# A change to a kernel

A Trainium2 kernel in raw Bass. Each change is traced through the code before it is run; then its result is given, and at the end why.

## The inputs

From the reference program:

~~~python
kernel_name = 'mk_seq_preln_d1_jaxref_r4_3fe075'
~~~

The reference program's inputs, by name, type and shape:

~~~text
L0_attn_inputs: float32 [16, 512, 256]
L0_attn_W_qkv: float32 [256, 4096]
L0_attn_W_out: float32 [2048, 256]
L0_ffn_U1: float32 [256, 64]
L0_ffn_V1: float32 [64, 1024]
L0_ffn_b1: float32 [1024]
L0_ffn_U2: float32 [1024, 64]
L0_ffn_V2: float32 [64, 256]
L0_ffn_b2: float32 [256]
~~~

## The kernel

This version passes the check below. Parts that the changes do not touch are left out, as marked.

~~~python
from contextlib import ExitStack
import concourse.bass as bass
from concourse import mybir
F32 = mybir.dt.float32
F16 = mybir.dt.float16
BF16 = mybir.dt.bfloat16
ALU = mybir.AluOpType
ACT = mybir.ActivationFunctionType
P = 128
D = 256
DC = D // P
S = 512
T = S // P
HD = 64
KV = 16
QD = 2 * KV * HD
KD = KV * HD
FF = 1024
FC = FF // P
RANK = 64
RING = 8
SEG = 5
# ... lines 23 to 25 left out
EPS = 1e-5
W_SCALE, WO_SCALE, FFN_SCALE = 16.0, 32.0, 8.0
# ... lines 28 to 40 left out
OUT_RING, OUT_GROUP, OUT_LAG, OUT_SEG = 8, 4, 12, 4
# ... lines 42 to 49 left out
def mask_count(i, s, n):
    return i.value() * len(POOL_MASKS) + POOL_MASKS.index((s, n)) + 1 - len([m for m in POOL_MASKS if m[0] < ATT])
ST1_AT = {(4 + t, 2): t for t in range(T)}
AG1_AT = {(4 + t, 3): t for t in range(T)}
VE1_AT, RS1_AT, NMR1_AT = (7, 4), (8, 2), (8, 4)
LN1_AT = {(9 + t, 3): t for t in range(T)}
RSTD2_AT = {(9 + t, 0): t for t in range(T)}
LN2_AT = {(9 + t, 2): t for t in range(T)}
LN2_T_AT = {(9 + t, 3): t for t in range(T)}
U1_AT = {(9 + t, 4): t for t in range(T)}
# ... lines 60 to 68 stand in the diff
    return divmod(SEG * s + n - lag, SEG)
def q_segment(s):
    return 2 if s % 2 or s == 0 else 1
def q_lag(s):
    return 1
def k_lag(s):
    return 1
# ... lines 76 to 79 left out
def projection_order():
    uses = []
    for s in range(KV):
        for n in range(SEG):
            if (s, n) in H_PAIRS:
                uses += [("h", 2 * H_PAIRS[s, n]), ("h", 2 * H_PAIRS[s, n] + 1)]
# ... lines 86 to 102 left out
                uses.append(("p", U1_AT[s, n]))
            if (s, n) == Y_AT:
                uses += [("y", 0), ("y", 1)]
            if (s, n) in U2_PAIRS:
                uses.append(("u", U2_PAIRS[s, n]))
    return uses
BANKS = 3
# ... lines 110 to 118 stand in the diff
    def __add__(self, n):
        return Count(self.i, self.regs, self.times, self.plus + n)
    __radd__ = __add__
    def __sub__(self, n):
        return self + -n
    def __mul__(self, n):
        return Count(self.i, self.regs, self.times * n, self.plus * n)
    __rmul__ = __mul__
    def __gt__(self, n):
        return bool(self.regs) or self.value() > n
    def value(self):
        return self.i * self.times + self.plus
def out_use(s):
    return (s - OUT_LAG) % KV // OUT_GROUP, (s - OUT_LAG) % KV % OUT_GROUP
# ... lines 133 to 135 left out
def out_in(mode, s):
    return mode in (FIRST, MID) if s >= OUT_LAG else mode in (MID, LAST)
# ... lines 138 to 141 left out
def layer(nc, x, w_qkv, w_out, u1, v1, b1, u2, v2, b2, k_aug, q_aug, ident_d, ident_b_d, causal_d, out):
    B = x.shape[0]
    ctx = ExitStack()
    with ctx:
# ... lines 146 to 149 left out
        def sem(name):
            return ctx.enter_context(nc.semaphore(name))
        wqkv = [sb(f"wqkv_{p}", [P, DC, QD + 2 * KD], F16) for p in ("hi", "lo")]
        wo = [sb(f"wo_{p}", [P, KV, D], F16) for p in ("hi", "lo")]
        u1s = [sb(f"u1_{p}", [P, DC, RANK], F16) for p in ("hi", "lo")]
        v1s = [sb(f"v1_{p}", [P, FF], F16) for p in ("hi", "lo")]
        v2s = [sb(f"v2_{p}", [P, D], F16) for p in ("hi", "lo")]
        u2s = sb("u2_hi_lo", [P, FC, 2 * RANK], F16)
        b1c = sb("b1_cols", [P, FC], F32)
        b2b = sb("b2_rows", [P, D], F32)
        ident = sb("ident", [P, P], F32)
        ident_b = sb("ident_bf16", [P, P], BF16)
        causal = sb("causal", [P, S], BF16)
        nhalf = sb("nhalf", [P, T], F32)
        qab = sb("q_operands", [P, 2, RING, 2, S], F16)
        qa, qb = qab[:, 0, :, :, :], qab[:, 1, :, :, :]
        qs = [sb(f"q_pair_{p}", [P, 2, S], F16) for p in ("hi", "lo")]
        ks = [sb(f"k_pair_{p}", [P, S], F16) for p in ("hi", "lo")]
        ka = sb("k_lo_hi", [P, RING, S], F16)
        kb = sb("k_hi_aug", [P, RING, S], F16)
        v_hi = sb("v_hi_one", [P, T, KV, HD + 1], F16)
        v_lo = sb("v_lo", [P, T, KV, HD], F16)
        p_f = sb("p_f32", [P, SEG, 512], F32)
# ... lines 173 to 183 left out
        xnt = [sb(f"xn_t_{p}", [P, DC, S], F16) for p in ("hi", "lo")]
        bst = sb("bn_stats", [P, T, 6], F32)
        agg = sb("bn_aggr", [P, T, 2], F32)
        veps = sb("var_eps", [P, T], F32)
        rstd = sb("rstd", [P, T], F32)
        nmr = sb("neg_mean_rstd", [P, T], F32)
        xacc = sb("x_acc", [P, T, D], F32)
        x2 = sb("x2_rows", [P, T, D], F32)
        bst2 = sb("bn_stats2", [P, T, 6], F32)
        agg2 = sb("bn_aggr2", [P, T, 2], F32)
        veps2 = sb("var_eps2", [P, T], F32)
        rstd2 = sb("rstd2", [P, T], F32)
        x2nt = [sb(f"x2n_t_{p}", [P, DC, P], F16) for p in ("hi", "lo")]
        pp = sb("ffn_p_hi_lo", [P, S], F16)
        h_f = sb("h_f32", [P, 2, S], F32)
        q_sum = sb("ffn_q_sum", [P, S], F32)
# ... lines 200 to 202 left out
        qf_hi, qf_lo = h_hi[:, 0, :], h_lo[:, 0, :]
        score_bank = [psum("scores0"), psum("scores1")]
        max_bank = [psum("max_scores0"), psum("max_scores1")]
        o_bank = psum("o_acc")
        proj_bank = [psum(f"proj{b}") for b in range(BANKS)]
        w_in = [sem(f"w_in{n}") for n in range(len(W_ORDER))]
        wo_in, small_in = [sem("wo_in0"), sem("wo_in1")], sem("small_in")
        ident_in, const_in, nhalf_set, set_done = sem("ident_in"), sem("const_in"), sem("nhalf_set"), sem("set_done")
        w_hi, wo_hi, small_hi, ones_set = sem("w_hi"), sem("wo_hi"), sem("small_hi"), sem("ones_set")
        w_lo, w_lo_pool, wo_lo = sem("w_lo"), sem("w_lo_pool"), sem("wo_lo")
        qaug_in = [sem(f"qaug_in{r}") for r in range(RING)]
        zeroed, x_in, k_rows = sem("zeroed"), sem("x_in"), sem("k_rows_set")
        xres_in, y_out = [sem(f"xres_in{t}") for t in range(T)], sem("y_out")
        qdup_in = [sem(f"qdup_in{r}") for r in range(RING)]
        kdup_in = [sem(f"kdup_in{r}") for r in range(RING // 2)]
        kaug_in = [sem(f"kaug_in{r}") for r in range(RING // 2)]
        m_in = [sem("m_in0"), sem("m_in1")]
        ot_in = [sem("ot_in0"), sem("ot_in1")]
        pe_scores, pe_max, pe_av, pe_m = sem("pe_scores"), sem("pe_max"), sem("pe_av"), sem("pe_m")
        pe_ln1, pe_ln2, pe_q, pe_k, pe_v = sem("pe_ln1"), sem("pe_ln2"), sem("pe_q"), sem("pe_k"), sem("pe_v")
        pe_op, pe_pp, pe_h, pe_u2, pe_y = sem("pe_op"), sem("pe_pp"), sem("pe_h"), sem("pe_u2"), sem("pe_y")
        hi_q, hi_k, hi_v, hi_o, hi_m = sem("hi_q"), sem("hi_k"), sem("hi_v"), sem("hi_o"), sem("hi_m")
# ... lines 225 to 230 stand in the diff
        lo_ln1, lo_ln2, lo_pp, lo_qf = sem("lo_ln1"), sem("lo_ln2"), sem("lo_pp"), sem("lo_qf")
        recip_done, o_done, y_done, b2_done = sem("recip_done"), sem("o_done"), sem("y_done"), sem("b2_done")
        st1, ag1, ve1, rs1, xn_done = sem("ln1_stats"), sem("ln1_aggr"), sem("ln1_veps"), sem("ln1_rstd"), sem("ln1_done")
        nm1 = sem("ln1_neg_mean_rstd")
        acc_done, st2, ag2, ve2, rs2, x2n_done = sem("acc_done"), sem("ln2_stats"), sem("ln2_aggr"), sem("ln2_veps"), sem("ln2_rstd"), sem("ln2_done")
        gate = sem("gate")
        block = ctx.enter_context(nc.Block())
# ... lines 238 to 240 left out
        def w_cols(part):
            return slice(W_ORDER[part] * W_COLS, (W_ORDER[part] + 1) * W_COLS)
        def w_low_done(part):
            return (w_lo, part + 1) if part < DVE_PARTS else (w_lo_pool, part - DVE_PARTS + 1)
        def at(count):
            if not isinstance(count, Count):
                return count
            if not count.regs:
                return count.value()
            if not count.plus:
                return count.regs[count.times]
            count.regs["eng"].reg_add(count.regs["target"], count.regs[count.times], count.plus)
            return count.regs["target"]
        def max_place(s, n):
            return max_bank[(SEG * s + n) % 2], 2
        def iterations(name, eng, body):
            body(Count(0), FIRST)
# ... lines 258 to 280 stand in the diff
            return proj_bank[PROJ["out", s]]
        def x_src(b):
            return x[b].rearrange("(t p) d -> p t d", p=P)
        @block.sync
        def _(sp):
            sp.sem_inc(y_out, FREE)
            sp.dma_start(xt[:, :, :], x_src(0)).then_inc(x_in, 16)
            sp.dma_start(ident[:, :], ident_d).then_inc(ident_in, 16)
            for part in range(len(W_ORDER)):
                for c in range(DC):
                    sp.dma_start(staged_w(c, part), w_qkv[c * P:(c + 1) * P, w_cols(part)]).then_inc(w_in[part], 16)
                if part == DVE_PARTS - 1:
                    sp.dma_start(causal[:, :], causal_d).then_inc(const_in, 16)
                    sp.dma_start(ident_b[:, :], ident_b_d).then_inc(const_in, 16)
                    sp.dma_start(b1c[:, :], b1).then_inc(const_in, 16)
                    sp.dma_start(b2b[:, :], b2.rearrange("(o d) -> o d", o=1).to_broadcast([P, D])).then_inc(const_in, 16)
            def load_small():
                small = p_hi[:, :, :].rearrange("p a b -> p (a b)").bitcast(F32)
                for r in range(2):
                    rows = slice(r * RANK, (r + 1) * RANK)
# ... lines 301 to 314 left out
            def body(i, mode):
                for s in steps(mode):
# ... lines 317 to 347 left out
                    if mode in (FIRST, MID):
# ... lines 349 to 355 left out
                        for h in range(2):
                            mine = qs[0][h * HD:(h + 1) * HD, s % 2, :]
                            sp.dma_start(qab[0:HD, :, r, h, :], mine.unsqueeze(1).to_broadcast([HD, 2, S])).then_inc(qdup_in[r], 16)
                        sp.wait_ge(lo_q, at(g + 1))
                        for h in range(2):
                            sp.dma_start(qa[HD:P, r, h, :], qs[1][h * HD:(h + 1) * HD, s % 2, :]).then_inc(qdup_in[r], 16)
                    if s in range(OUT_LAG - 2, OUT_LAG + 2) and mode in (FIRST, MID):
                        t = s - (OUT_LAG - 2)
                        if 16 * i + t - 3 > 0:
                            sp.wait_ge(acc_done, at(16 * i + t - 3))
                        sp.dma_start(xacc[:, t, :], x_src(i.value())[:, t, :]).then_inc(xres_in[t], 16)
                    if mode == FIRST and s == 2:
                        load_small()
                    if mode == FIRST and s in (3, 4):
                        load_wo(s - 3)
                    if s == X_LOAD and mode in (FIRST, MID):
                        sp.wait_ge(pe_ln1, at(2 * (i + 1)))
                        sp.dma_start(xt[:, :, :], x_src((i + 1).value() % B)).then_inc(x_in, 16)
                    if s == STORE_AT and ffn_in(i, s):
                        done = ffn_batch(i, s)
# ... lines 376 to 382 stand in the diff
            pe.sem_inc(pe_pp, FREE)
            pe.sem_inc(pe_h, FREE)
            pe.sem_inc(pe_ln2, FREE)
            pe.sem_inc(pe_y, FREE)
            def mm(out_ap, lhs, rhs, start, stop):
                return nc.tensor.matmul(out_ap, lhs, rhs, start=start, stop=stop, skip_group_check=True)
            def split_mm(out_ap, lhs, rhs, first=True, last=True):
                mm(out_ap, lhs[1], rhs[0], first, False)
                mm(out_ap, lhs[0], rhs[1], False, False)
                return mm(out_ap, lhs[0], rhs[0], False, last)
            pe.wait_ge(ident_in, 16)
            def transpose_x(b, pair):
                bank = proj_bank[PROJ["x", pair]]
                if pair == 0:
                    pe.wait_ge(xn_done, at(T * (b + 1)))
                for c in range(DC):
                    for t in range(2):
                        col = (c * 2 + t) * P
                        last = nc.tensor.transpose(bank[:, col:col + P], xt[:, 2 * pair + t, c * P:(c + 1) * P], ident[:, :])
# ... lines 402 to 404 left out
            proj_free = {PROJ["x", pair]: (lo_ln1, pair + 1) for pair in range(2)}
            def body(i, mode):
                def next_proj(use, semaphore, count):
                    b = PROJ[use]
                    if b in proj_free:
                        read, times = proj_free[b]
                        pe.wait_ge(read, at(times))
                    proj_free[b] = (semaphore, count)
                    return proj_bank[b]
                def scores(s, n):
# ... lines 415 to 422 left out
                    bank = score_bank[(SEG * s + n) % 2]
                    for h, kt, off, width in SCORE_BLOCKS[n]:
# ... lines 425 to 429 left out
                        last = mm(o, kb[:, r, keys], qb[:, r, h, kt * P:S], False, True)
# ... lines 431 to 479 left out
                def project(bank, col, semaphore):
                    weights(col // W_COLS)
                    for c in range(DC):
                        last = split_mm(bank[:, :], [w[:, c, col:col + P] for w in wqkv],
                                        [v[:, c, :] for v in xnt], c == 0, c == DC - 1)
                    last.then_inc(semaphore, 1)
                def project_v(s):
                    t, half = s % 8, s // 8
                    bank = next_proj(("v", s), lo_v, i * 8 + half * 4 + t + 1)
                    col = QD + KD + half * 512
                    weights(col // W_COLS)
                    for c in range(DC):
                        last = split_mm(bank[:, :], [v[:, c, t * P:(t + 1) * P] for v in xnt],
                                        [w[:, c, col:col + 512] for w in wqkv], c == 0, c == DC - 1)
                    last.then_inc(pe_v, 1)
                def project_out(s):
                    group, t = out_use(s)
                    bank = next_proj(("out", s), acc_done, 16 * i + s - OUT_LAG + 1)
# ... lines 498 to 500 left out
                    for k in range(OUT_GROUP):
                        kv = OUT_GROUP * group + k
                        last = split_mm(bank[:, 0:D], [ot[:, kv % OUT_RING, part, t * P:(t + 1) * P] for part in range(2)],
                                        [w[:, kv, :] for w in wo], k == 0, k == OUT_GROUP - 1)
                    last.then_inc(pe_op, 1)
                def project_out_end():
# ... lines 507 to 510 left out
                    for k in range(OUT_GROUP):
# ... lines 512 to 514 left out
                        for t in range(T):
                            last = split_mm(out_place(LAST, OUT_LAG - T + t)[:, 0:D],
                                            [ot[:, kv % OUT_RING, part, t * P:(t + 1) * P] for part in range(2)],
                                            [w[:, kv, :] for w in wo], k == 0, k == OUT_GROUP - 1)
                            if k == OUT_GROUP - 1:
                                last.then_inc(pe_op, 1)
                def transpose_x2(t):
                    u = (i - 1) * 4 + t
                    bank = next_proj(("ln2", t), lo_ln2, u + 1)
                    pe.wait_ge(x2n_done, at(u + 1))
                    for c in range(DC):
                        last = nc.tensor.transpose(bank[:, c * P:(c + 1) * P], x2n[:, c * P:(c + 1) * P], ident[:, :])
                    last.then_inc(pe_ln2, 1)
                def ffn_p(t):
                    u = (i - 1) * 4 + t
                    bank = next_proj(("p", t), lo_pp, u + 1)
                    pe.wait_ge(lo_ln2, at(u + 1))
                    for c in range(DC):
                        last = split_mm(bank[0:RANK, 0:P], [w[:, c, :] for w in u1s],
                                        [v[:, c, :] for v in x2nt], c == 0, c == DC - 1)
# ... lines 535 to 561 stand in the diff
                        pe.wait_ge(lo_h, at(f * FC + c + 1 + FREE))
                        mm(bank[:, :], u2s[:, c, :], h_lo[:, c % 2, :], False, c % 2 == 1).then_inc(pe_u2, 1)
                def ffn_y(f, pair):
                    bank = next_proj(("y", pair), y_done, 2 * f + pair + 1 + FREE)
                    if pair == 0:
                        pe.wait_ge(lo_qf, at(f + 1 + FREE))
                    for t in range(2):
                        tok = slice((2 * pair + t) * P, (2 * pair + t + 1) * P)
                        last = split_mm(bank[:, t * D:(t + 1) * D], [qf_hi[:, tok], qf_lo[:, tok]],
                                        [v[:, :] for v in v2s])
                    last.then_inc(pe_y, 1)
                for s in steps(mode):
# ... lines 574 to 579 left out
                    if mode == FIRST and s == OUT_LAG:
                        pe.wait_ge(wo_lo, 2)
                    for n in range(SEG):
# ... lines 583 to 599 left out
                        elif n == OUT_SEG and out_in(mode, s) and not (mode == LAST and s > OUT_LAG - T):
                            project_out(s)
                        if n == q_segment(s) and mode in (FIRST, MID):
                            if s == 0:
                                pe.wait_ge(lo_ln1, at(2 * (i + 1)))
                            project(next_proj(("q", s), lo_q, i * KV + s + 1), s * P, pe_q)
# ... lines 606 to 609 left out
                        if n == V_SEG and s % 8 < 4 and mode in (FIRST, MID):
                            project_v(s)
                        if (s, n) in U1_AT and mode != FIRST:
                            ffn_p(U1_AT[s, n])
                        if (s, n) == Y_AT and ffn_in(i, s):
                            ffn_y(ffn_batch(i, s), 0)
                            ffn_y(ffn_batch(i, s), 1)
# ... lines 617 to 622 stand in the diff
                return nc.scalar.activation(out_ap, in_ap, ACT.Copy, scale=scale)
            def high_w(part):
                act.wait_ge(w_in[part], 16 * DC)
                for c in range(DC):
                    last = copy(wqkv[0][:, c, w_cols(part)], staged_w(c, part), W_SCALE)
                    if part >= DVE_PARTS:
                        last = copy(staged_w(c, part), staged_w(c, part), W_SCALE)
                last.then_inc(w_hi, 1)
            for part in range(DVE_PARTS):
                high_w(part)
            def high_x(b, pair):
                act.wait_ge(pe_ln1, at(2 * b + pair + 1))
                copy(xnt[0][:, :, pair * 256:(pair + 1) * 256],
                     proj_bank[PROJ["x", pair]][:, :].rearrange("p (c q) -> p c q", c=DC)).then_inc(hi_ln1, 1)
            high_x(0, 0)
            high_x(0, 1)
            def high_wo(half):
                act.wait_ge(wo_in[half], 16)
                copy(wo[0][:, half * KV // 2:(half + 1) * KV // 2, :], staged_wo[half], WO_SCALE)
                copy(staged_wo[half], staged_wo[half], WO_SCALE).then_inc(wo_hi, 1)
            def high_small():
                act.wait_ge(small_in, 96)
                small = p_hi[:, :, :].rearrange("p a b -> p (a b)").bitcast(F32)
                for high, raw in ((v1s[0][:, :], small[:, 0:FF]),
# ... lines 647 to 650 left out
                    last = copy(raw, raw, FFN_SCALE)
                last.then_inc(small_hi, 1)
            def body(i, mode):
                def proj(*use):
                    return proj_bank[PROJ[use]]
# ... lines 656 to 683 left out
                for s in steps(mode):
# ... lines 685 to 688 left out
                    for n in range(SEG):
# ... lines 690 to 706 left out
                        if segment == V_SEG and sv in ACT_V and mode in (FIRST, MID):
                            t, half = sv % 8, sv // 8
# ... lines 709 to 731 left out
                        if n == K_SEG and s % 2 == 1 and mode in (FIRST, MID):
                            high_k(s)
                        if (s, n) in LN1_AT and mode in (FIRST, MID):
# ... lines 735 to 737 left out
                            nc.scalar.activation(xt[:, t, :], xt[:, t, :], ACT.Identity, bias=nmr[:, t:t + 1],
                                                 scale=rstd[:, t:t + 1]).then_inc(xn_done, 1)
                        if mode != FIRST:
                            if (s, n) in LN2_T_AT:
                                u = (i - 1) * 4 + LN2_T_AT[s, n]
                                act.wait_ge(pe_ln2, at(u + 1 + FREE))
                                act.wait_ge(pe_pp, at(u + FREE))
                                copy(x2nt[0][:, :, :], proj("ln2", LN2_T_AT[s, n])[:, 0:D].rearrange("p (c q) -> p c q", c=DC)).then_inc(hi_ln2, 1)
                        if ffn_in(i, s):
                            f = ffn_batch(i, s)
                            if (s, n) in h_pairs(i, s):
                                pair = h_pairs(i, s)[s, n]
# ... lines 750 to 756 stand in the diff
                                copy(qf_hi, q_sum[:, :], 1.0 / FFN_SCALE).then_inc(hi_qf, 1)
                        if mode == FIRST and s > 0:
                            if (s, n) in W_AT:
                                high_w(W_AT[s, n])
                            if (s, n) == SMALL_AT:
                                high_small()
# ... lines 763 to 768 stand in the diff
                return nc.vector.scalar_tensor_tensor(out=out_ap, in0=bank, scalar=scale, in1=high,
                                                      op0=ALU.mult, op1=ALU.subtract)
            def ln1_first():
                dve.wait_ge(x_in, 16)
                for t in range(T):
                    nc.vector.bn_stats(bst[:, t, :], xt[:, t, :]).then_inc(st1, 1)
                dve.wait_ge(st1, T)
                dve.sem_inc(gate, 1)
                for t in range(T):
                    nc.vector.bn_aggr(agg[:, t, :], bst[:, t, :]).then_inc(ag1, 1)
                dve.wait_ge(ag1, T)
                nc.vector.tensor_scalar(veps[:, :], agg[:, :, 1], EPS, None, ALU.add).then_inc(ve1, 1)
                low_w(0)
                dve.wait_ge(rs1, 1)
                for t in range(T):
                    nc.vector.tensor_scalar(xt[:, t, :], xt[:, t, :], agg[:, t, 0:1], rstd[:, t:t + 1],
                                            ALU.subtract, ALU.mult).then_inc(xn_done, 1)
            def low_w(part):
                dve.wait_ge(w_hi, part + 1)
                for c in range(DC):
                    last = low(wqkv[1][:, c, w_cols(part)], staged_w(c, part), wqkv[0][:, c, w_cols(part)], W_SCALE)
# ... lines 790 to 805 left out
            def body(i, mode):
                def proj(*use):
                    return proj_bank[PROJ[use]]
                def maxima(s, n):
# ... lines 810 to 815 left out
                    for h, qt, off in MAX_BLOCKS[n]:
                        bank = max_place(s, n)[0][:, off:off + (qt + 1) * P]
                        col = 2 * ((s - 2) % 4) + h
                        last = nc.vector.tensor_tensor_reduce(
# ... lines 820 to 838 left out
                def statistics(s):
                    t = out_use(s)[1]
                    u = (i - 1) * 4 + t
                    dve.wait_ge(acc_done, at(16 * i + s - OUT_LAG + 1))
                    nc.vector.bn_stats(bst2[:, t, :], x2[:, t, :]).then_inc(st2, 1)
                    dve.wait_ge(st2, at(u + 1))
                    dve.sem_inc(gate, 1)
                    nc.vector.bn_aggr(agg2[:, t, :], bst2[:, t, :]).then_inc(ag2, 1)
                    dve.wait_ge(ag2, at(u + 1))
                    nc.vector.tensor_scalar(veps2[:, t:t + 1], agg2[:, t, 1:2], EPS, None, ALU.add).then_inc(ve2, 1)
# ... lines 849 to 872 left out
                for s in steps(mode):
# ... lines 874 to 876 left out
                    for n in range(SEG):
# ... lines 878 to 889 left out
                        if before(s, n, PP_LAG) in U1_AT and mode != FIRST:
                            t = U1_AT[before(s, n, PP_LAG)]
                            dve.wait_ge(hi_pp, at((i - 1) * 4 + t + 1))
                            cols = slice(t * P, (t + 1) * P)
                            low(pp[RANK:P, cols], proj("p", t)[0:RANK, 0:P], pp[0:RANK, cols], 1.0 / FFN_SCALE).then_inc(lo_pp, 1)
                        if n == K_SEG + k_lag(s) and s % 2 == 1 and mode in (FIRST, MID):
                            dve.wait_ge(hi_k, at(i * (KV // 2) + (s + 1) // 2))
                            low(ks[1][:, :], proj("k", s)[:, :], ks[0][:, :], KV_OUT).then_inc(lo_k, 1)
# ... lines 898 to 900 left out
                        if segment == V_SEG and sv in ACT_V and mode in (FIRST, MID):
                            dve.wait_ge(hi_v, at(i * len(ACT_V) + ACT_V.index(sv) + 1))
                            low_v(sv)
                        if n == q_segment(s) + q_lag(s) and mode in (FIRST, MID):
                            dve.wait_ge(hi_q, at(g + 1))
                            low(qs[1][:, s % 2, :], proj("q", s)[:, :], qs[0][:, s % 2, :], Q_OUT).then_inc(lo_q, 1)
                        if n == OUT_SEG and out_in(mode, s):
                            if mode == LAST and s >= OUT_LAG - T:
                                if s == OUT_LAG - T:
# ... lines 910 to 917 stand in the diff
                                    statistics(s)
                        if mode != FIRST:
                            if (s, n) in LN2_T_AT:
                                u = (i - 1) * 4 + LN2_T_AT[s, n]
                                dve.wait_ge(hi_ln2, at(u + 1))
                                low(x2nt[1][:, :, :], proj("ln2", LN2_T_AT[s, n])[:, 0:D].rearrange("p (c q) -> p c q", c=DC),
                                    x2nt[0][:, :, :], 1.0).then_inc(lo_ln2, 1)
                        if ffn_in(i, s):
                            f = ffn_batch(i, s)
                            if (s, n) in split_pairs(i, s):
                                pair = split_pairs(i, s)[s, n]
                                for c in (2 * pair, 2 * pair + 1):
                                    dve.wait_ge(gelu_done, at(f * FC + c + 1))
                                    if c >= 2:
                                        dve.wait_ge(pe_u2, at(f * FC + c - 1))
                                    elif c == 0:
                                        dve.wait_ge(pe_y, at(2 * f + FREE))
                                    nc.vector.tensor_copy(h_hi[:, c % 2, :], h_f[:, c % 2, :]).then_inc(hi_h, 1)
# ... lines 936 to 938 left out
                            if (s, n) == Y_AT:
                                for pair in range(2):
                                    dve.wait_ge(pe_y, at(2 * f + pair + 1 + FREE))
                                    if pair == 0:
                                        dve.wait_ge(b2_done, at(4 * (f + 1)))
                                    rows = x2[:, 2 * pair:2 * pair + 2, :]
                                    nc.vector.scalar_tensor_tensor(out=rows, in0=proj("y", pair)[:, :].rearrange("p (t d) -> p t d", d=D),
                                                                   scalar=1.0 / FFN_SCALE, in1=rows, op0=ALU.mult,
                                                                   op1=ALU.add).then_inc(y_done, 1)
                        if n in (1, 3) and in_stage(mode, s, ATT + 1):
                            normalise(s, n // 2)
                        if (s, n) in X_PAIRS and mode in (FIRST, MID):
                            pair = X_PAIRS[s, n]
                            if pair == 0:
                                dve.wait_ge(pe_q, at((i + 1) * KV))
                            dve.wait_ge(pe_ln1, at(2 * (i + 1) + pair + 1))
                            nc.vector.tensor_copy(xnt[0][:, :, pair * 256:(pair + 1) * 256],
                                                  proj("x", pair)[:, :].rearrange("p (c q) -> p c q", c=DC)).then_inc(hi_ln1, 1)
                            low_x(i + 1, pair)
                        if (s, n) in u2_pairs(i, s):
                            f, pair = ffn_batch(i, s), u2_pairs(i, s)[s, n]
# ... lines 960 to 969 stand in the diff
                                t = ST1_AT[s, n]
                                if t == 0:
                                    dve.wait_ge(x_in, at(16 * (i + 2)))
                                nc.vector.bn_stats(bst[:, t, :], xt[:, t, :]).then_inc(st1, 1)
                            if (s, n) in AG1_AT:
                                t = AG1_AT[s, n]
                                dve.wait_ge(st1, at(T * (i + 1) + t + 1))
                                dve.sem_inc(gate, 1)
                                nc.vector.bn_aggr(agg[:, t, :], bst[:, t, :]).then_inc(ag1, 1)
                            if (s, n) == VE1_AT:
                                dve.wait_ge(ag1, at(T * (i + 2)))
                                nc.vector.tensor_scalar(veps[:, :], agg[:, :, 1], EPS, None, ALU.add).then_inc(ve1, 1)
                            if (s, n) == NMR1_AT:
                                dve.wait_ge(rs1, at(i + 2))
                                nc.vector.scalar_tensor_tensor(out=nmr[:, :], in0=agg[:, :, 0], scalar=-1.0, in1=rstd[:, :],
                                                               op0=ALU.mult, op1=ALU.mult).then_inc(nm1, 1)
                        if n == V_SEG and s in DVE_V and mode in (FIRST, MID):
                            high_v(s)
# ... lines 988 to 993 stand in the diff
            pool.wait_ge(nhalf_set, 1)
            def power1(b):
                pool.wait_ge(ve1, at(b + 1))
                nc.gpsimd.tensor_tensor(rstd[:, :], veps[:, :], nhalf[:, :], ALU.pow).then_inc(rs1, 1)
            power1(0)
            pool.wait_ge(xn_done, T)
            nc.gpsimd.memset(kb[HD:P, :, :].bitcast(F32), 0.0).then_inc(k_rows, 1)
            pool.wait_ge(k_rows, 1)
            nc.gpsimd.memset(kb[MAX0:MAX0 + 2, :, :], 1.0).then_inc(k_rows, 1)
            pool.wait_ge(k_rows, 2)
            for part, r in enumerate(W_ORDER):
                if part > 0:
                    pool.wait_ge(zeroed, part)
                if part >= DVE_PARTS:
                    pool.wait_ge(w_hi, part + 1)
                    for c in range(DC):
                        last = nc.gpsimd.tensor_tensor(wqkv[1][:, c, w_cols(part)], staged_w(c, part),
                                                       wqkv[0][:, c, w_cols(part)], ALU.subtract)
# ... lines 1012 to 1024 left out
            for half in range(2):
                pool.wait_ge(wo_hi, half + 1)
                rows = slice(half * KV // 2, (half + 1) * KV // 2)
                nc.gpsimd.tensor_tensor(wo[1][:, rows, :], staged_wo[half], wo[0][:, rows, :],
                                        ALU.subtract).then_inc(wo_lo, 1)
            def body(i, mode):
# ... lines 1031 to 1041 left out
                def low_h(f, c):
                    pool.wait_ge(hi_h, at(f * FC + c + 1))
                    nc.gpsimd.tensor_tensor(h_lo[:, c % 2, :], h_f[:, c % 2, :], h_hi[:, c % 2, :],
                                            ALU.subtract).then_inc(lo_h, 1)
                for s in steps(mode):
                    for n in range(SEG):
# ... lines 1048 to 1053 left out
                        if n == 0 and in_stage(mode, s, ATT + 2):
                            slot = (s - ATT - 2) % 2
                            pool.wait_ge(hi_o, at(i * KV + s - ATT - 1))
                            nc.gpsimd.tensor_tensor(o_hl[:, slot, 1, :], o_f[:, slot, :, :].rearrange("p t c -> p (t c)"),
                                                    o_hl[:, slot, 0, :], ALU.subtract).then_inc(lo_o, 1)
                        if (s, n) == RS1_AT and mode in (FIRST, MID):
                            power1(i + 1)
                        if mode != FIRST:
                            if (s, n) in RSTD2_AT:
                                t = RSTD2_AT[s, n]
                                pool.wait_ge(ve2, at((i - 1) * 4 + t + 1))
                                nc.gpsimd.tensor_tensor(rstd2[:, t:t + 1], veps2[:, t:t + 1], nhalf[:, 0:1],
                                                        ALU.pow).then_inc(rs2, 1)
                            if before(s, n, 1) in LN2_AT:
                                t = LN2_AT[before(s, n, 1)]
                                pool.wait_ge(x2n_done, at((i - 1) * 4 + t + 1))
                                nc.gpsimd.tensor_tensor(x2[:, t, :], x2[:, t, :], b2b[:, :], ALU.add).then_inc(b2_done, 1)
                        if (s, n) in split_pairs(i, s):
                            low_h(ffn_batch(i, s), 2 * split_pairs(i, s)[s, n])
                        so, segment = before(s, n, ODD_LAG)
                        j = i if so >= 0 else i - 1
                        if (so % KV, segment) in split_pairs(j, so % KV):
# ... lines 1076 to 1081 stand in the diff
    import numpy as np
    slope = (np.float64(2.0) ** -0.25) ** np.arange(1, 2 * KV + 1)
    slope = slope.astype(np.float32).astype(np.float64)
    s1 = slope.astype(np.float16).astype(np.float64)
    s2 = (slope - s1).astype(np.float16).astype(np.float64)
    pos = np.arange(S, dtype=np.float64)
    sk = (s1 + s2)[:, None] * pos[None, :]
# ... lines 1089 to 1093 left out
    k_aug = np.zeros((AUG, KV, S), np.float16)
    q_aug = np.zeros((AUG, RING, 2, S), np.float16)
    for h in range(2):
        rows = [parts[0][h::2], np.broadcast_to(-s1[h::2, None], (KV, S)), parts[1][h::2],
                np.broadcast_to(-s2[h::2, None], (KV, S)), parts[2][h::2]]
        for j, row in enumerate(rows):
            k_aug[5 * h + j] = row.astype(np.float16)
            q_aug[5 * h + j, :, h, :] = (pos if j in (1, 3) else np.ones(S)).astype(np.float16)
    ident = np.eye(P, dtype=np.float32)
# ... lines 1103 to 1105 left out
def kernel(**inputs):
# ... lines 1107 to 1113 left out
    k_aug, q_aug, ident, causal = constants()
# ... lines 1115 to 1125 left out
~~~

## The check

Each version is built for the chip and then run in the instruction-level simulator with its race detector on. The run must end, and the outputs must be finite and agree with the reference within bounds. A version can fail by a data race, a semaphore race, a deadlock, NaN or inf, wrong values, a read of memory that it has not written, or a refusal by the build. The simulator fills memory that was never written with NaN and refuses most reads of bytes that still belong to an earlier tile.

## Change 1, to the kernel above

~~~diff
--- before.py
+++ after.py
@@ -60,9 +60,6 @@
 H_PAIRS = {(13, 1): 0, (15, 1): 1, (1, 1): 2, (3, 1): 3}
 SPLIT_PAIRS = {(13, 2): 0, (15, 2): 1, (1, 2): 2, (3, 2): 3}
 U2_PAIRS = {(14, 3): 0, (0, 3): 1, (2, 3): 2, (4, 3): 3}
-END_H_PAIRS = {(13, 1): 0, (14, 1): 1, (15, 1): 2, (0, 1): 3}
-END_SPLIT_PAIRS = {(13, 2): 0, (14, 2): 1, (15, 2): 2, (0, 2): 3}
-END_U2_PAIRS = {(14, 3): 0, (15, 3): 1, (0, 3): 2, (1, 3): 3}
 QF_AT, Y_AT, STORE_AT = (5, 0), (5, 3), 5
 X_PAIRS = {(15, 3): 0, (15, 4): 1}
 def before(s, n, lag):
@@ -110,9 +107,9 @@
 PROJ = {use: k % BANKS for k, use in enumerate(projection_order())}
 MULTIPLES = (1, 2, 4, 8, 16, 32, 64, 80, 128, 192)
 FREE = 1
-FIRST, MID, LAST, TAIL = "first", "mid", "last", "tail"
+FIRST, MID, LAST = "first", "mid", "last"
 def steps(mode):
-    return range(STORE_AT + 1) if mode == TAIL else range(KV)
+    return range(OUT_LAG - T + 1) if mode == LAST else range(KV)
 class Count:
     def __init__(self, i, regs=None, times=1, plus=0):
         self.i, self.regs, self.times, self.plus = i, regs, times, plus
@@ -225,6 +222,7 @@
         hi_v_dve = sem("hi_v_dve")
         hi_ln1, hi_ln2, hi_pp, hi_qf = sem("hi_ln1"), sem("hi_ln2"), sem("hi_pp"), sem("hi_qf")
         exp_done, masked, hi_p, lo_p = sem("exp_done"), sem("masked"), sem("hi_p"), sem("lo_p")
+        hi_h_act = sem("hi_h_act")
         gelu_done, hi_h, lo_h = sem("gelu_done"), sem("hi_h"), sem("lo_h")
         u_acc = sem("ffn_q_sum_done")
         max_done, lo_q, lo_k, lo_v, lo_o, lo_m = sem("max_done"), sem("lo_q"), sem("lo_k"), sem("lo_v"), sem("lo_o"), sem("lo_m")
@@ -258,23 +256,25 @@
             for i in range(1, B):
                 body(Count(i), MID)
             body(Count(B), LAST)
-            body(Count(B + 1), TAIL)
         def ffn_batch(i, s):
             return i - 1 if s >= 8 else i - 2
         def ffn_in(i, s):
             return 0 <= ffn_batch(i, s).value() < B
-        def at_end(f):
-            return f.value() == B - 1
         def h_pairs(i, s):
-            return {} if not ffn_in(i, s) else END_H_PAIRS if at_end(ffn_batch(i, s)) else H_PAIRS
+            return H_PAIRS if ffn_in(i, s) else {}
         def split_pairs(i, s):
-            return {} if not ffn_in(i, s) else END_SPLIT_PAIRS if at_end(ffn_batch(i, s)) else SPLIT_PAIRS
+            return SPLIT_PAIRS if ffn_in(i, s) else {}
         def u2_pairs(i, s):
-            return {} if not ffn_in(i, s) else END_U2_PAIRS if at_end(ffn_batch(i, s)) else U2_PAIRS
-        def h_place(f, c):
-            return max_bank[c % 2] if at_end(f) else proj_bank[PROJ["h", c]]
-        def u_place(f, pair):
-            return score_bank[pair % 2] if at_end(f) else proj_bank[PROJ["u", pair]]
+            return U2_PAIRS if ffn_in(i, s) else {}
+        h_end = max_bank + score_bank + proj_bank[0:2]
+        xn2 = p_f[:, 0:2, :].rearrange("p a (b d) -> p (a b) d", d=D)
+        hs_f = qa.rearrange("p r h s -> p (r h s)").bitcast(F32).rearrange("p (c s) -> p c s", s=S)
+        hs_hi, hs_lo = kb, ka
+        U_END, H_END = T * (B - 1), FC * (B - 1)
+        ACT_H = (1, 3, 5)
+        DVE_H = [c for c in range(FC) if c not in ACT_H]
+        def pair_cols(pair):
+            return slice(pair * 2 * P, (pair + 1) * 2 * P)
         def out_place(mode, s):
             if mode == LAST and s >= OUT_LAG - T:
                 return (max_bank + score_bank)[out_use(s)[1]]
@@ -376,7 +376,11 @@
                         sp.wait_ge(y_done, at(2 * (done + 1) + FREE))
                         sp.dma_start(out[done.value()].rearrange("(t p) d -> p t d", p=P), x2[:, :, :]).then_inc(y_out, 16)
             iterations("sp", sp, body)
-            sp.wait_ge(y_out, 16 * B + FREE)
+            for half in range(2):
+                sp.wait_ge(y_done, 2 * (B - 1) + half + 1 + FREE)
+                tiles = slice(2 * half, 2 * half + 2)
+                sp.dma_start(out[B - 1].rearrange("(t p) d -> p t d", p=P)[:, tiles, :], x2[:, tiles, :]).then_inc(y_out, 16)
+            sp.wait_ge(y_out, 16 * (B + 1) + FREE)
             sp.wait_ge(x_in, 16 * (B + 1))
         @block.tensor
         def _(pe):
@@ -535,27 +539,13 @@
                     last.then_inc(pe_pp, 1)
                 def ffn_h(f, pair):
                     for c in (2 * pair, 2 * pair + 1):
-                        if at_end(f):
-                            bank = h_place(f, c)
-                            if c < 2:
-                                pe.wait_ge(acc_done, at(16 * (f + 1)))
-                            else:
-                                pe.wait_ge(gelu_done, at(f * FC + c - 1))
-                        else:
-                            bank = next_proj(("h", c), gelu_done, f * FC + c + 1)
+                        bank = next_proj(("h", c), gelu_done, f * FC + c + 1)
                         if c == 0:
                             pe.wait_ge(lo_pp, at(4 * (f + 1)))
                         mm(bank[:, :], v1s[1][:, c * P:(c + 1) * P], pp[:, :], True, False)
                         mm(bank[:, :], v1s[0][:, c * P:(c + 1) * P], pp[:, :], False, True).then_inc(pe_h, 1)
                 def ffn_u2(f, pair):
-                    if at_end(f):
-                        bank = u_place(f, pair)
-                        if pair < 2:
-                            pe.wait_ge(acc_done, at(16 * (f + 1)))
-                        else:
-                            pe.wait_ge(u_acc, at(f * 4 + pair - 1))
-                    else:
-                        bank = next_proj(("u", pair), u_acc, f * 4 + pair + 1)
+                    bank = next_proj(("u", pair), u_acc, f * 4 + pair + 1)
                     for c in (2 * pair, 2 * pair + 1):
                         pe.wait_ge(hi_h, at(f * FC + c + 1))
                         mm(bank[:, :], u2s[:, c, :], h_hi[:, c % 2, :], c % 2 == 0, False)
@@ -617,6 +607,52 @@
                         if (s, n) in u2_pairs(i, s):
                             ffn_u2(ffn_batch(i, s), u2_pairs(i, s)[s, n])
             iterations("pe", pe, body)
+            def end_bank(b):
+                read, times = proj_free[b]
+                pe.wait_ge(read, at(times))
+                return proj_bank[b]
+            for pair in range(2):
+                bank = end_bank(pair)
+                for t in range(2):
+                    pe.wait_ge(x2n_done, U_END + 2 * pair + t + 1)
+                    for c in range(DC):
+                        col = (c * 2 + t) * P
+                        last = nc.tensor.transpose(bank[:, col:col + P], xn2[:, 2 * pair + t, c * P:(c + 1) * P], ident[:, :])
+                last.then_inc(pe_ln2, 1)
+            bank = end_bank(2)
+            for pair in range(2):
+                pe.wait_ge(lo_ln2, U_END + pair + 1)
+                for c in range(DC):
+                    last = split_mm(bank[0:RANK, pair_cols(pair)], [w[:, c, :] for w in u1s],
+                                    [v[:, c, pair_cols(pair)] for v in xnt], c == 0, c == DC - 1)
+                last.then_inc(pe_pp, 1)
+            def h_end_mm(c):
+                bank = h_end[c % len(h_end)]
+                if c >= len(h_end):
+                    pe.wait_ge(gelu_done, H_END + c - len(h_end) + 1)
+                mm(bank[:, :], v1s[1][:, c * P:(c + 1) * P], pp[:, :], True, False)
+                mm(bank[:, :], v1s[0][:, c * P:(c + 1) * P], pp[:, :], False, True).then_inc(pe_h, 1)
+            def u2_end(c):
+                pe.wait_ge(hi_h_act if c in ACT_H else hi_h, ACT_H.index(c) + 1 if c in ACT_H else H_END + DVE_H.index(c) + 1)
+                mm(o_bank[:, :], u2s[:, c, :], hs_hi[:, c, :], c == 0, False)
+                pe.wait_ge(lo_h, H_END + c + 1 + FREE)
+                mm(o_bank[:, :], u2s[:, c, :], hs_lo[:, c, :], False, c == FC - 1).then_inc(pe_u2, 1)
+            pe.wait_ge(acc_done, 16 * B)
+            pe.wait_ge(o_done, 2 * KV * B)
+            pe.wait_ge(lo_pp, U_END + 2)
+            for c in range(FC):
+                h_end_mm(c)
+                if c >= len(h_end) - 1:
+                    u2_end(c - len(h_end) + 1)
+            for c in range(FC - len(h_end) + 1, FC):
+                u2_end(c)
+            for half in range(2):
+                bank = proj_bank[2] if half == 0 else h_end[0]
+                pe.wait_ge(lo_qf, B - 1 + half + 1 + FREE)
+                for t in range(2):
+                    tok = slice((2 * half + t) * P, (2 * half + t + 1) * P)
+                    last = split_mm(bank[:, t * D:(t + 1) * D], [qf_hi[:, tok], qf_lo[:, tok]], [v[:, :] for v in v2s])
+                last.then_inc(pe_y, 1)
         @block.scalar
         def _(act):
             def copy(out_ap, in_ap, scale=1.0):
@@ -750,7 +786,7 @@
                                 for c in (2 * pair, 2 * pair + 1):
                                     act.wait_ge(pe_h, at(f * FC + c + 1 + FREE))
                                     act.wait_ge(lo_h, at(f * FC + max(c - 1, 0) + FREE))
-                                    nc.scalar.activation(h_f[:, c % 2, :], h_place(f, c)[:, :], ACT.Gelu_apprx_tanh,
+                                    nc.scalar.activation(h_f[:, c % 2, :], proj("h", c)[:, :], ACT.Gelu_apprx_tanh,
                                                          bias=b1c[:, c:c + 1], scale=1.0 / FFN_SCALE).then_inc(gelu_done, 1)
                             if (s, n) == QF_AT:
                                 act.wait_ge(u_acc, at((f + 1) * 4))
@@ -763,6 +799,26 @@
                             if (s, n) in WO_AT:
                                 high_wo(WO_AT[s, n])
             iterations("act", act, body)
+            nc.scalar.activation(nmr[:, 0:1], nmr[:, 0:1], ACT.Gelu_apprx_tanh, bias=b1c[:, 0:1], scale=1.0)
+            for pair in range(2):
+                act.wait_ge(pe_ln2, U_END + pair + 1 + FREE)
+                copy(xnt[0][:, :, pair_cols(pair)],
+                     proj_bank[pair][:, :].rearrange("p (c q) -> p c q", c=DC)).then_inc(hi_ln2, 1)
+            for pair in range(2):
+                act.wait_ge(pe_pp, U_END + pair + 1 + FREE)
+                copy(pp[0:RANK, pair_cols(pair)], proj_bank[2][0:RANK, pair_cols(pair)], 1.0 / FFN_SCALE).then_inc(hi_pp, 1)
+            def high_h(c):
+                act.wait_ge(gelu_done, H_END + c + 1)
+                copy(hs_hi[:, c, :], hs_f[:, c, :]).then_inc(hi_h_act, 1)
+            for c in range(FC):
+                act.wait_ge(pe_h, H_END + c + 1 + FREE)
+                nc.scalar.activation(hs_f[:, c, :], h_end[c % len(h_end)][:, :], ACT.Gelu_apprx_tanh,
+                                     bias=b1c[:, c:c + 1], scale=1.0 / FFN_SCALE).then_inc(gelu_done, 1)
+                if c in ACT_H:
+                    high_h(c)
+            act.wait_ge(pe_u2, H_END + FC)
+            for half in range(2):
+                copy(qf_hi[:, pair_cols(half)], o_bank[:, pair_cols(half)], 1.0 / FFN_SCALE).then_inc(hi_qf, 1)
         @block.vector
         def _(dve):
             def low(out_ap, bank, high, scale):
@@ -910,8 +966,6 @@
                                     dve.wait_ge(acc_done, at(16 * i - T))
                                     for k in range(T):
                                         residual(s + k)
-                                    for k in range(T):
-                                        statistics(s + k)
                             else:
                                 residual(s)
                                 if s in range(OUT_LAG - T, OUT_LAG) and mode != FIRST:
@@ -960,10 +1014,10 @@
                             dve.wait_ge(pe_u2, at(f * FC + 2 * pair + 2))
                             if pair == 0:
                                 dve.wait_ge(lo_qf, at(f + FREE))
-                                nc.vector.tensor_copy(q_sum[:, :], u_place(f, 0)[:, :]).then_inc(u_acc, 1)
+                                nc.vector.tensor_copy(q_sum[:, :], proj("u", 0)[:, :]).then_inc(u_acc, 1)
                             else:
                                 dve.wait_ge(u_acc, at(f * 4 + pair))
-                                nc.vector.tensor_tensor(q_sum[:, :], u_place(f, pair)[:, :], q_sum[:, :],
+                                nc.vector.tensor_tensor(q_sum[:, :], proj("u", pair)[:, :], q_sum[:, :],
                                                         ALU.add).then_inc(u_acc, 1)
                         if mode in (FIRST, MID):
                             if (s, n) in ST1_AT:
@@ -988,6 +1042,48 @@
                             dve.wait_ge(hi_v_dve, at(i * len(DVE_V) + DVE_V.index(s) + 1))
                             low_v(s)
             iterations("dve", dve, body)
+            for t in range(T):
+                dve.wait_ge(acc_done, 16 * B - T + t + 1)
+                nc.vector.bn_stats(bst2[:, t, :], x2[:, t, :]).then_inc(st2, 1)
+            for t in range(T):
+                dve.wait_ge(st2, U_END + t + 1)
+                dve.sem_inc(gate, 1)
+                nc.vector.bn_aggr(agg2[:, t, :], bst2[:, t, :]).then_inc(ag2, 1)
+            dve.wait_ge(ag2, U_END + T)
+            nc.vector.tensor_scalar(veps2[:, :], agg2[:, :, 1], EPS, None, ALU.add).then_inc(ve2, 1)
+            dve.wait_ge(rs2, U_END + 1)
+            for t in range(T):
+                nc.vector.tensor_scalar(xn2[:, t, :], x2[:, t, :], agg2[:, t, 0:1], rstd2[:, t:t + 1],
+                                        ALU.subtract, ALU.mult).then_inc(x2n_done, 1)
+            for pair in range(2):
+                dve.wait_ge(hi_ln2, U_END + pair + 1)
+                low(xnt[1][:, :, pair_cols(pair)], proj_bank[pair][:, :].rearrange("p (c q) -> p c q", c=DC),
+                    xnt[0][:, :, pair_cols(pair)], 1.0).then_inc(lo_ln2, 1)
+            for pair in range(2):
+                dve.wait_ge(hi_pp, U_END + pair + 1)
+                low(pp[RANK:P, pair_cols(pair)], proj_bank[2][0:RANK, pair_cols(pair)], pp[0:RANK, pair_cols(pair)],
+                    1.0 / FFN_SCALE).then_inc(lo_pp, 1)
+            def low_h(c):
+                dve.wait_ge(hi_h_act if c in ACT_H else hi_h, ACT_H.index(c) + 1 if c in ACT_H else H_END + DVE_H.index(c) + 1)
+                nc.vector.tensor_tensor(hs_lo[:, c, :], hs_f[:, c, :], hs_hi[:, c, :], ALU.subtract).then_inc(lo_h, 1)
+            for c in range(FC):
+                dve.wait_ge(gelu_done, H_END + c + 1)
+                if c in DVE_H:
+                    nc.vector.tensor_copy(hs_hi[:, c, :], hs_f[:, c, :]).then_inc(hi_h, 1)
+                if c > 0:
+                    low_h(c - 1)
+            low_h(FC - 1)
+            for half in range(2):
+                dve.wait_ge(hi_qf, B - 1 + half + 1)
+                low(qf_lo[:, pair_cols(half)], o_bank[:, pair_cols(half)], qf_hi[:, pair_cols(half)],
+                    1.0 / FFN_SCALE).then_inc(lo_qf, 1)
+            dve.wait_ge(b2_done, 4 * B)
+            for half in range(2):
+                bank = proj_bank[2] if half == 0 else h_end[0]
+                dve.wait_ge(pe_y, 2 * (B - 1) + half + 1 + FREE)
+                rows = x2[:, 2 * half:2 * half + 2, :]
+                nc.vector.scalar_tensor_tensor(out=rows, in0=bank[:, :].rearrange("p (t d) -> p t d", d=D),
+                                               scalar=1.0 / FFN_SCALE, in1=rows, op0=ALU.mult, op1=ALU.add).then_inc(y_done, 1)
         @block.gpsimd
         def _(pool):
             pool.sem_inc(lo_h, FREE)
@@ -1076,6 +1172,11 @@
                             low_h(ffn_batch(j, so % KV), 2 * split_pairs(j, so % KV)[so % KV, segment] + 1)
             pool.wait_ge(const_in, 64)
             iterations("pool", pool, body)
+            pool.wait_ge(ve2, U_END + 1)
+            nc.gpsimd.tensor_tensor(rstd2[:, :], veps2[:, :], nhalf[:, :], ALU.pow).then_inc(rs2, 1)
+            for t in range(T):
+                pool.wait_ge(x2n_done, U_END + t + 1)
+                nc.gpsimd.tensor_tensor(x2[:, t, :], x2[:, t, :], b2b[:, :], ALU.add).then_inc(b2_done, 1)
 _NAMES = ["L0_attn_inputs", "L0_attn_W_qkv", "L0_attn_W_out", "L0_ffn_U1", "L0_ffn_V1", "L0_ffn_b1",
           "L0_ffn_U2", "L0_ffn_V2", "L0_ffn_b2"]
 def constants():
~~~

### Trace

1. Hunks in order.
   - The END_* tables, TAIL, `at_end`, `h_place` and `u_place` go; `steps(LAST)` becomes `range(9)`.
   - `hi_h_act` is new. `h_end` lists max0, max1, scores0, scores1, proj0, proj1. `xn2` lies on `p_f`, `hs_f` on `qa`, `hs_hi` on `kb`, `hs_lo` on `ka`.
   - SP stores the last batch in two halves on `y_out`.
   - PE gets an epilogue: transposes into proj0/1, P into proj2, H over six banks, U2 into `o_bank`, Y into proj2 and max0.
   - ACT, DVE and Pool get matching epilogues on `hi_ln2`, `hi_pp`, `gelu_done`, `hi_qf`, `st2`, `ag2`, `ve2`, `lo_*`, `y_done`, `rs2`, `b2_done`.
   - The four `statistics(s + k)` calls leave the LAST body.

2. Shapes. `qa` holds 8·2·512 = 8192 F16 per partition, which is 4096 F32 = 8×512, so `hs_f` is [P, 8, 512]. `kb` and `ka` are [P, 8, 512] F16. `p_f[:, 0:2, :]` is 1024 F32 = 4×256. Every view fits and no new SBUF is taken.

3. What does the shorter LAST lose? With i = B and s = 0..8, batch B-2 keeps its pairs at (1,1), (3,1), its U2 at (0,3), (2,3), (4,3), QF and Y at s = 5, and the store at s = 5. Batch B-1 loses LN2 at 9..12 and H at 13 and 15, which the epilogue replaces. The residuals run at s = 8. The stage helper's lines are left out, so attention lags are not traced.

4. Loop counts. The MID bodies give four `st2`, `ag2`, `ve2`, `rs2` and `x2n_done` per batch, so they stand at 4(B-1) = `U_END`. Then DVE adds `st2` 1..4 and `ag2` 4, waits `ag2 >= U_END + T`, and adds one `ve2`. Pool's `wait_ge(ve2, U_END + 1)` passes and adds one `rs2`, which DVE's `wait_ge(rs2, U_END + 1)` accepts. `b2_done` ends at 4B. These agree.

5. H counts. `gelu_done` and `hi_h` stand at 8(B-1) and `lo_h` at 8(B-1)+1. DVE_H is 0, 2, 4, 6, 7, giving `hi_h` indices 1..5; ACT_H gives `hi_h_act` 1..3. `lo_h` moves from Pool to DVE: can increments mix? PE's U2 of batch B-2 waited for every Pool `lo_h`, and DVE waited for its `pe_u2`, so Pool's increments come first.

6. Deadlock? PE issues h0..h5, then `u2_end(0)`, which needs `low_h(0)`; DVE runs that at c = 1 after gelu 1, whose matmul is already issued. h6 waits gelu 0 and h7 waits gelu 1. `u2_end(2)` comes after h7 and needs `low_h(2)`, run at c = 3. The chain advances to c = 7 without a cycle.

7. Reused SBUF. PE reaches H after `pe.wait_ge(acc_done, 16 * B)`, ACT writes `hs_f` after `pe_h`, and DVE writes `hs_hi` and `hs_lo` after `gelu_done`. Scores that read `qa`, `ka`, `kb` precede those matmuls on PE, where the Trainium skill's TensorE page says matmuls complete in program order. `xn2` is written after the last residuals, which follow the final attention products. The gelu warm-up touches `nmr`, last written before the `nm1` work ACT has consumed.

8. Store. The loop leaves `y_out` at 16(B-1)+1; two DMAs add 32, matching `16 * (B + 1) + FREE`. Each half waits for its own `y_done`.

9. PSUM bank by bank. proj0 and proj1 take one pair each, filled with 512 columns, then read by ACT and by DVE through `hi_ln2`. PE returns to them as h4 and h5 after `lo_ln2` U_END+2. max0 serves h0, h6 and Y half 1, each behind `gelu_done` or `lo_qf`. These are serialized.

10. proj2 carries both P pairs: `bank = end_bank(2)` stands before `for pair in range(2)`, with pair 0 in columns 0:256 and pair 1 in 256:512. Pair 0 ends with `pe_pp` = U_END+1+FREE. PE's next wait is only `lo_ln2 >= U_END + 2`, a release by DVE's LN2 low part. Does any line make PE wait for pair 0's readers? `hi_pp` is not awaited by PE, and `lo_pp` is first awaited after both pairs, at `pe.wait_ge(lo_pp, U_END + 2)`.

11. ACT's pair 0 copy starts on that first `pe_pp` and reads `proj_bank[2][0:RANK, 0:256]`, while PE writes `bank[0:RANK, 256:512]` with six matmuls. Both are partitions 0..63, quadrants 0 and 1 of one bank. DVE's `low` of pair 0 after `hi_pp` likewise has no order against those matmuls. Columns are disjoint, so no byte changes hands, and pair 1's `start` clears only written-bits after pair 0's sum is complete. The values are sound, but the Trainium skill's PSUM page says two engines in one bank and quadrant at once collide even at disjoint columns.

12. Is the overlap likely in time? DVE runs pair 1's LN2 low directly after pair 0's when `hi_ln2` is ready; meanwhile PE is on pair 0's six matmuls. PE can therefore go straight from pair 0 to pair 1, just when ACT begins reading. Nothing printed delays it.

13. Two further spots of the same sort. After `hi_pp` U_END+1, DVE reads pair 0 of proj2 while ACT may read pair 1. In `o_bank`, nothing orders ACT's second `copy(qf_hi[:, pair_cols(half)], ...)` and DVE's first `low(qf_lo...)`: DVE waits only for the first `hi_qf`. Those are read against read, which that page also counts as a collision.

14. Finals. DVE's Y adds read proj2 and max0, separate banks, each behind its `pe_y`; x2 is behind `b2_done` 4B. Operands are legal: Pool touches only SBUF, and each DVE instruction takes at most one PSUM input.

15. Weighing. Counts, aliases and progress all close. What stays open is proj2 during the P stage: PE's write of pair 1 against ACT's and DVE's reads of pair 0 in the same bank and quadrants, with no semaphore between them. A detector that works by bank should meet this first; one that compares only bytes would let the version through. The forecast is a data race as a PSUM bank conflict, with real doubt over the detector's granularity.

Verdict before the run: it fails with a data race (chance of passing: 45 in 100).

### Result

The version failed with a data race.

~~~text
PsumBankConflict: PSUM bank conflict (core 0): Activation READ(proj2) and the earlier PE WRITE(proj2) both use PSUM bank 7, partitions 0-31, and nothing orders them: the earlier instruction is PE instruction #30288 and engine Activation is only synchronized with PE instructions through #30282.
Prior Instruction I-40405 :  PE Matmult out=[dt.float32@proj2_set+256:[[512, 64], [1, 256]]] in=[dt.float16@xn_t_hi_set+768:[[1024, 128], [1, 256]], dt.float16@u1_hi_set+64:[[128, 128], [1, 64]]] start_tensor_calc=False stop_tensor_calc=True tile_size=(128, 64) tile_position=(0, 0)  update:S[pe_pp]++1
Current Instruction I-51436 : ACT Activation wait:S[pe_pp]>=62 out=[dt.float16@ffn_p_hi_lo_set:[[512, 64], [1, 256]]] in=[dt.float32@proj2_set:[[512, 64], [1, 256]], 0, 0.125, 0] func=ActivationFunctionType.Copy  update:S[hi_pp]++1
~~~

## Trying a fix

Step 11 found it: `pe_pp` >= 62 is pair 0's signal, and PE #30288 writes `proj2` at +256, pair 1's columns, unordered against ACT's read. PE must wait for pair 0's `lo_pp`, which also orders step 13's `proj2` reads; its `o_bank` reads need ACT to wait on `lo_qf`.

~~~diff
--- before.py
+++ after.py
@@ -622,4 +622,5 @@
             bank = end_bank(2)
             for pair in range(2):
+                pe.wait_ge(lo_pp, U_END + pair)
                 pe.wait_ge(lo_ln2, U_END + pair + 1)
                 for c in range(DC):
@@ -819,4 +820,5 @@
             act.wait_ge(pe_u2, H_END + FC)
             for half in range(2):
+                act.wait_ge(lo_qf, B - 1 + half + FREE)
                 copy(qf_hi[:, pair_cols(half)], o_bank[:, pair_cols(half)], 1.0 / FFN_SCALE).then_inc(hi_qf, 1)
         @block.vector
~~~

DVE's pair 0 `low` follows ACT's copy, so `lo_pp` at `U_END + 1` closes both reads before PE writes pair 1. That `low` needs only `lo_ln2` and `hi_pp` work already fed, so no cycle forms. `lo_qf` stands at `B - 1 + FREE` after the loop, and half 0's `low` needs only the first `hi_qf`. The main risk is a later fault in the long epilogue that this stop hid, perhaps through an alias whose last readers are left out. Chance of passing: 77 in 100.

The patched version passed the check.

The run confirms that the patched version passes the whole check; it was not run on a chip. `pe.wait_ge(lo_pp, U_END + pair)` cures the reported fault and gives up the overlap of PE's pair 1 with pair 0's readers in `proj2`. The `lo_qf` wait orders reads that no run reported and gives up an overlap in `o_bank`; no run tested that hunk alone, so its need for the check is not proven. The value given for `lo_qf` after the loop is inferred from the printed waits; its increments before the epilogue stand in left-out lines.

## Why change 1 failed

The rule is on the Trainium skill's PSUM page and in the message: two engines in one bank and quadrant must be ordered, at disjoint columns too. In the kernel before the change, `next_proj` made PE wait for the bank's recorded reader before each new use. The epilogue calls `end_bank(2)` once for both pairs, so only pair 0 had that protection.

On a chip the result could be harmed (not run): the page measured PSUM_COLLISION, status 1004 and wrong reads when such accesses overlap.

The trace in hindsight. The forecast was right. Steps 10 and 11 decided it, naming the reported pair.

Step 9 is false in "each behind `gelu_done` or `lo_qf`": h0 has no gelu wait, but stands behind `acc_done` 16·B and `lo_pp`. Step 3 is false in "H at 13 and 15": the removed END_H_PAIRS stood at 13, 14, 15 and, in TAIL, 0.

Step 12's timing was a guess; the message needs only missing order. Step 7 leaned partly on left-out lines, and it names only DVE as the writer of `hs_hi`: ACT writes chunks 1, 3 and 5 in `high_h`, also after `gelu_done`.

The result settles the doubt over granularity for a write against a read: the check compares bank and partitions, not only bytes. Step 13's read-against-read spots were not reported. The patched version orders both, so the runs do not show whether the check would have stopped at them.

To carry over. When a change splits work into halves that share one PSUM bank and quadrant, check that accesses of different engines are ordered, such as the second half's writer after the first half's readers, and two engines' reads too. Otherwise give each half its own bank or its own quadrants; disjoint columns do not help.
